# Layer-output copy into U moved from the Vector queue to the Scalar queue of the pipelined tile loop

A Trainium2 kernel in raw Bass, reviewed for correctness before it was run.

## The reference

~~~python
import numpy as np
import jax
import jax.numpy as jnp
def _softmax(x, axis=-1):
    return jax.nn.softmax(x, axis=axis)
def _gelu(x):
    return jax.nn.gelu(x, approximate=True)
def _silu(x):
    return jax.nn.silu(x)
def _sigmoid(x):
    return jax.nn.sigmoid(x)
def _layernorm(x, axis=-1, eps=1e-05):
    m = jnp.mean(x, axis=axis, keepdims=True)
    v = jnp.var(x, axis=axis, keepdims=True)
    return (x - m) / jnp.sqrt(v + eps)
def _scatter_add(tgt, idx, src, axis=0):
    return tgt.at[idx].add(src)
def _segment_sum(src, seg, n):
    return jax.ops.segment_sum(src, seg, n)
kernel_name = 'mk_vit_tower_cls_d1_tok_img4096_r4_efc593'
def setup_inputs(seed: int=0):
    np.random.seed(seed)
    _w = jnp.asarray
    def _rec_inputs():
        import jax
        import jax.numpy as jnp
        _rk = jax.random.key(seed)
        x = -0.00348982 + 0.707501 * jax.random.normal(jax.random.fold_in(_rk, 1), (64, 128, 64, 2), jnp.float32)
        cls_tok = 0.02 * jax.random.normal(jax.random.fold_in(_rk, 5), (1, 1, 1024), jnp.float32)
        return (x, cls_tok)
    x, cls_tok = _rec_inputs()
    def _L0_tok_setup():
        import jax, jax.numpy as jnp
        import numpy as np
        H, N, S, CH, LEN = (128, 64, 128, 1, 1024)
        def _s4d_kernel(log_dt, C, B, inv_A_real, A_imag, L):
            dt = jnp.exp(log_dt)
            Cc = C[..., 0] + 1j * C[..., 1]
            Bc = B[..., 0] + 1j * B[..., 1]
            A = -jnp.exp(inv_A_real) + 1j * A_imag
            rep = H // A.shape[0]
            A = jnp.tile(A, (rep, 1))
            Bc = jnp.tile(Bc, (rep, 1))
            dtA = A * dt[:, None]
            Cc = Bc[None, :, :] * Cc
            Cc = Cc * (jnp.exp(dtA) - 1.0) / A
            ell = jnp.arange(L, dtype=jnp.float32)
            V = jnp.exp(dtA[:, :, None] * ell)
            K = 2.0 * jnp.einsum('chn,hnl->chl', Cc, V).real
            return K.astype(jnp.float32)
        key = jax.random.key(seed)
        k1, k2 = jax.random.split(key, 2)
        log_dt = jax.random.uniform(k1, (H,), minval=float(np.log(0.001)), maxval=float(np.log(0.1))).astype(jnp.float32)
        inv_A_real = jnp.full((S, N), float(np.log(0.5)), dtype=jnp.float32)
        A_imag = jnp.tile((np.pi * jnp.arange(N, dtype=jnp.float32))[None, :], (S, 1))
        B = jnp.stack([jnp.ones((S, N), jnp.float32), jnp.zeros((S, N), jnp.float32)], axis=-1)
        C = (jax.random.normal(k2, (CH, H, N, 2)) * 0.5 ** 0.5).astype(jnp.float32)
        return {'log_dt': log_dt, 'C': C, 'B': B, 'inv_A_real': inv_A_real, 'A_imag': A_imag, 'L': LEN}
    _L0_tok_all = _L0_tok_setup()
    _L0_tok_in = {k: v for k, v in _L0_tok_all.items() if k in ('log_dt', 'B', 'inv_A_real', 'A_imag')}
    del _L0_tok_all
    def _L0_attn_setup():
        import jax, jax.numpy as jnp
        import numpy as np
        HID = 1024
        DM = 128
        DIN = 2 * DM
        DST = 16
        HD = 64
        NH = DIN // HD
        DCONV = 7
        CONV_DIM = DIN + 2 * DST
        DIN_PROJ = 2 * DIN + 2 * DST + 2 * NH
        SEQ, BATCH = (512, 4)
        def _causal_conv(x, w, b):
            y = jax.lax.conv_general_dilated(jnp.transpose(x, (0, 2, 1)), w, (1,), [(DCONV - 1, 0)], feature_group_count=CONV_DIM, dimension_numbers=('NCH', 'OIH', 'NCH'))
            return jnp.transpose(y, (0, 2, 1)) + b
        def _ssm_scan(x, dt, A, B, C):
            dA = jnp.exp(dt * A)
            dBx = dt[..., None] * x
            def step(h, t):
                dA_t, dBx_t, B_t, C_t = t
                h = dA_t[:, :, None, None] * h + dBx_t[..., None] * B_t[:, None, None, :]
                y = jnp.einsum('bhpn,bn->bhp', h, C_t)
                return (h, y)
            h0 = jnp.zeros((x.shape[0], NH, HD, DST), x.dtype)
            _, ys = jax.lax.scan(step, h0, (jnp.moveaxis(dA, 1, 0), jnp.moveaxis(dBx, 1, 0), jnp.moveaxis(B, 1, 0), jnp.moveaxis(C, 1, 0)))
            return jnp.moveaxis(ys, 0, 1)
        def _hydra(u, in_w, conv_w, conv_b, dt_bias, A_log, D, fcD_w, norm_w, out_w):
            b, l, _ = u.shape
            zxbcdt = u @ in_w.T
            z = zxbcdt[..., :DIN]
            xBC = zxbcdt[..., DIN:DIN + CONV_DIM]
            dt2 = zxbcdt[..., DIN + CONV_DIM:]
            dt_fw = jax.nn.softplus(dt2[..., :NH] + dt_bias)
            dt_bw = jax.nn.softplus(jnp.flip(dt2[..., NH:], 1) + dt_bias)
            xBC = jax.nn.silu(_causal_conv(xBC, conv_w, conv_b))
            xs = xBC[..., :DIN]
            Bm = xBC[..., DIN:DIN + DST]
            Cm = xBC[..., DIN + DST:]
            A = -jnp.exp(A_log)
            x4 = xs.reshape(b, l, NH, HD)
            y_fw = _ssm_scan(x4, dt_fw, A, Bm, Cm).reshape(b, l, DIN)
            y_bw = jnp.flip(_ssm_scan(jnp.flip(x4, 1), dt_bw, A, jnp.flip(Bm, 1), jnp.flip(Cm, 1)).reshape(b, l, DIN), 1)
            zero = jnp.zeros((b, 1, DIN), u.dtype)
            y = jnp.concatenate([zero, y_fw[:, :-1]], 1) + jnp.concatenate([y_bw[:, 1:], zero], 1)
            y = y + xs * jnp.repeat(xs @ fcD_w.T + D, HD, axis=-1)
            yz = y * jax.nn.silu(z)
            y = yz * jax.lax.rsqrt(jnp.mean(jnp.square(yz), -1, keepdims=True) + 1e-05) * norm_w
            return y @ out_w.T
        key = jax.random.key(seed)
        ks = jax.random.split(key, 12)
        rn = lambda k, shape, s=0.02: jax.random.normal(k, shape, jnp.float32) * s
        dt = jnp.exp(jax.random.uniform(ks[5], (NH,), jnp.float32, np.log(0.001), np.log(0.1)))
        return dict(x=jax.random.normal(ks[0], (SEQ, BATCH, HID), jnp.float32), w_down=rn(ks[1], (DM, HID)), b_down=jnp.zeros((DM,), jnp.float32), w_up=rn(ks[2], (HID, DM)), b_up=jnp.zeros((HID,), jnp.float32), gate1=jnp.asarray(0.6, jnp.float32), hy_in_w=rn(ks[3], (DIN_PROJ, DM)), hy_conv_w=rn(ks[4], (CONV_DIM, 1, DCONV), 0.2), hy_conv_b=jnp.zeros((CONV_DIM,), jnp.float32), hy_dt_bias=jnp.log(jnp.expm1(dt)), hy_A_log=jnp.log(jax.random.uniform(ks[6], (NH,), jnp.float32, 1.0, 16.0)), hy_D=jnp.ones((NH,), jnp.float32), hy_fcD_w=rn(ks[7], (NH, DIN)), hy_norm_w=jnp.ones((DIN,), jnp.float32), hy_out_w=rn(ks[8], (DM, DIN)))
    _L0_attn_all = _L0_attn_setup()
    _L0_attn_in = {k: v for k, v in _L0_attn_all.items() if k in ('w_down', 'b_down', 'w_up', 'b_up', 'gate1', 'hy_in_w', 'hy_conv_w', 'hy_conv_b', 'hy_dt_bias', 'hy_A_log', 'hy_D', 'hy_fcD_w', 'hy_norm_w', 'hy_out_w')}
    del _L0_attn_all
    def _L0_ffn_setup():
        import jax, jax.numpy as jnp
        import numpy as np
        SCALING = 32.0 / 16.0
        key = jax.random.key(seed)
        ks = jax.random.split(key, 7)
        B, T, D, O, R, E = (4, 512, 1024, 1024, 16, 8)
        x = jax.random.normal(ks[0], (B, T, D), dtype=jnp.float32)
        base_W = jax.random.normal(ks[1], (O, D), dtype=jnp.float32) * D ** (-0.5)
        base_b = jax.random.normal(ks[2], (O,), dtype=jnp.float32) * 0.01
        router_W = jax.random.normal(ks[3], (2 * E - 1, D), dtype=jnp.float32) * D ** (-0.5)
        router_b = jax.random.normal(ks[4], (2 * E - 1,), dtype=jnp.float32) * 0.01
        A = jax.random.normal(ks[5], (E, R, D), dtype=jnp.float32) * D ** (-0.5)
        Bm = jax.random.normal(ks[6], (E, O, R), dtype=jnp.float32) * R ** (-0.5)
        assigned_idx = 0
        others = [i for i in range(E) if i != assigned_idx]
        expert_map = jnp.array([assigned_idx] * E + others, dtype=jnp.int32)
        return {'x': x, 'base_W': base_W, 'base_b': base_b, 'router_W': router_W, 'router_b': router_b, 'A': A, 'B': Bm, 'expert_map': expert_map}
    _L0_ffn_all = _L0_ffn_setup()
    _L0_ffn_in = {k: v for k, v in _L0_ffn_all.items() if k in ('base_W', 'base_b', 'router_W', 'router_b', 'A', 'B', 'expert_map')}
    del _L0_ffn_all
    return {'x': x, 'cls_tok': cls_tok, 'L0_tok_log_dt': _L0_tok_in['log_dt'], 'L0_tok_B': _L0_tok_in['B'], 'L0_tok_inv_A_real': _L0_tok_in['inv_A_real'], 'L0_tok_A_imag': _L0_tok_in['A_imag'], 'L0_attn_w_down': _L0_attn_in['w_down'], 'L0_attn_b_down': _L0_attn_in['b_down'], 'L0_attn_w_up': _L0_attn_in['w_up'], 'L0_attn_b_up': _L0_attn_in['b_up'], 'L0_attn_gate1': _L0_attn_in['gate1'], 'L0_attn_hy_in_w': _L0_attn_in['hy_in_w'], 'L0_attn_hy_conv_w': _L0_attn_in['hy_conv_w'], 'L0_attn_hy_conv_b': _L0_attn_in['hy_conv_b'], 'L0_attn_hy_dt_bias': _L0_attn_in['hy_dt_bias'], 'L0_attn_hy_A_log': _L0_attn_in['hy_A_log'], 'L0_attn_hy_D': _L0_attn_in['hy_D'], 'L0_attn_hy_fcD_w': _L0_attn_in['hy_fcD_w'], 'L0_attn_hy_norm_w': _L0_attn_in['hy_norm_w'], 'L0_attn_hy_out_w': _L0_attn_in['hy_out_w'], 'L0_ffn_base_W': _L0_ffn_in['base_W'], 'L0_ffn_base_b': _L0_ffn_in['base_b'], 'L0_ffn_router_W': _L0_ffn_in['router_W'], 'L0_ffn_router_b': _L0_ffn_in['router_b'], 'L0_ffn_A': _L0_ffn_in['A'], 'L0_ffn_B': _L0_ffn_in['B'], 'L0_ffn_expert_map': _L0_ffn_in['expert_map']}
def reference(x, cls_tok, L0_tok_log_dt, L0_tok_B, L0_tok_inv_A_real, L0_tok_A_imag, L0_attn_w_down, L0_attn_b_down, L0_attn_w_up, L0_attn_b_up, L0_attn_gate1, L0_attn_hy_in_w, L0_attn_hy_conv_w, L0_attn_hy_conv_b, L0_attn_hy_dt_bias, L0_attn_hy_A_log, L0_attn_hy_D, L0_attn_hy_fcD_w, L0_attn_hy_norm_w, L0_attn_hy_out_w, L0_ffn_base_W, L0_ffn_base_b, L0_ffn_router_W, L0_ffn_router_b, L0_ffn_A, L0_ffn_B, L0_ffn_expert_map):
    import jax
    import jax.numpy as jnp
    def _L0_tok_ref(log_dt, C, B, inv_A_real, A_imag, L):
        import jax, jax.numpy as jnp
        import numpy as np
        H, N, S, CH, LEN = (128, 64, 128, 1, 1024)
        def _s4d_kernel(log_dt, C, B, inv_A_real, A_imag, L):
            dt = jnp.exp(log_dt)
            Cc = C[..., 0] + 1j * C[..., 1]
            Bc = B[..., 0] + 1j * B[..., 1]
            A = -jnp.exp(inv_A_real) + 1j * A_imag
            rep = H // A.shape[0]
            A = jnp.tile(A, (rep, 1))
            Bc = jnp.tile(Bc, (rep, 1))
            dtA = A * dt[:, None]
            Cc = Bc[None, :, :] * Cc
            Cc = Cc * (jnp.exp(dtA) - 1.0) / A
            ell = jnp.arange(L, dtype=jnp.float32)
            V = jnp.exp(dtA[:, :, None] * ell)
            K = 2.0 * jnp.einsum('chn,hnl->chl', Cc, V).real
            return K.astype(jnp.float32)
        return _s4d_kernel(log_dt, C, B, inv_A_real, A_imag, L)
    def _L0_attn_ref(x, w_down, b_down, w_up, b_up, gate1, hy_in_w, hy_conv_w, hy_conv_b, hy_dt_bias, hy_A_log, hy_D, hy_fcD_w, hy_norm_w, hy_out_w):
        import jax, jax.numpy as jnp
        import numpy as np
        HID = 1024
        DM = 128
        DIN = 2 * DM
        DST = 16
        HD = 64
        NH = DIN // HD
        DCONV = 7
        CONV_DIM = DIN + 2 * DST
        DIN_PROJ = 2 * DIN + 2 * DST + 2 * NH
        SEQ, BATCH = (512, 4)
        def _causal_conv(x, w, b):
            y = jax.lax.conv_general_dilated(jnp.transpose(x, (0, 2, 1)), w, (1,), [(DCONV - 1, 0)], feature_group_count=CONV_DIM, dimension_numbers=('NCH', 'OIH', 'NCH'))
            return jnp.transpose(y, (0, 2, 1)) + b
        def _ssm_scan(x, dt, A, B, C):
            dA = jnp.exp(dt * A)
            dBx = dt[..., None] * x
            def step(h, t):
                dA_t, dBx_t, B_t, C_t = t
                h = dA_t[:, :, None, None] * h + dBx_t[..., None] * B_t[:, None, None, :]
                y = jnp.einsum('bhpn,bn->bhp', h, C_t)
                return (h, y)
            h0 = jnp.zeros((x.shape[0], NH, HD, DST), x.dtype)
            _, ys = jax.lax.scan(step, h0, (jnp.moveaxis(dA, 1, 0), jnp.moveaxis(dBx, 1, 0), jnp.moveaxis(B, 1, 0), jnp.moveaxis(C, 1, 0)))
            return jnp.moveaxis(ys, 0, 1)
        def _hydra(u, in_w, conv_w, conv_b, dt_bias, A_log, D, fcD_w, norm_w, out_w):
            b, l, _ = u.shape
            zxbcdt = u @ in_w.T
            z = zxbcdt[..., :DIN]
            xBC = zxbcdt[..., DIN:DIN + CONV_DIM]
            dt2 = zxbcdt[..., DIN + CONV_DIM:]
            dt_fw = jax.nn.softplus(dt2[..., :NH] + dt_bias)
            dt_bw = jax.nn.softplus(jnp.flip(dt2[..., NH:], 1) + dt_bias)
            xBC = jax.nn.silu(_causal_conv(xBC, conv_w, conv_b))
            xs = xBC[..., :DIN]
            Bm = xBC[..., DIN:DIN + DST]
            Cm = xBC[..., DIN + DST:]
            A = -jnp.exp(A_log)
            x4 = xs.reshape(b, l, NH, HD)
            y_fw = _ssm_scan(x4, dt_fw, A, Bm, Cm).reshape(b, l, DIN)
            y_bw = jnp.flip(_ssm_scan(jnp.flip(x4, 1), dt_bw, A, jnp.flip(Bm, 1), jnp.flip(Cm, 1)).reshape(b, l, DIN), 1)
            zero = jnp.zeros((b, 1, DIN), u.dtype)
            y = jnp.concatenate([zero, y_fw[:, :-1]], 1) + jnp.concatenate([y_bw[:, 1:], zero], 1)
            y = y + xs * jnp.repeat(xs @ fcD_w.T + D, HD, axis=-1)
            yz = y * jax.nn.silu(z)
            y = yz * jax.lax.rsqrt(jnp.mean(jnp.square(yz), -1, keepdims=True) + 1e-05) * norm_w
            return y @ out_w.T
        x_init = x
        h = x @ w_down.T + b_down
        h = jnp.transpose(h, (1, 0, 2))
        h = jax.nn.gelu(h, approximate=False)
        xmid = h
        hp = (hy_in_w, hy_conv_w, hy_conv_b, hy_dt_bias, hy_A_log, hy_D, hy_fcD_w, hy_norm_w, hy_out_w)
        h = _hydra(h, *hp)
        h = _hydra(h, *hp)
        alpha = jax.nn.sigmoid(gate1)
        h = alpha * xmid + (1.0 - alpha) * h
        h = xmid + h
        h = h @ w_up.T + b_up
        return x_init + jnp.transpose(h, (1, 0, 2))
    def _L0_ffn_ref(x, base_W, base_b, router_W, router_b, A, B, expert_map):
        import jax, jax.numpy as jnp
        import numpy as np
        SCALING = 32.0 / 16.0
        E = A.shape[0]
        base_out = jnp.einsum('btd,od->bto', x, base_W) + base_b
        logits = jnp.einsum('btd,nd->btn', x, router_W) + router_b
        probs = jax.nn.softmax(logits, axis=-1)
        topk_p, topk_i = jax.lax.top_k(probs, E)
        mapped = expert_map[topk_i]
        onehot = (mapped[..., None] == jnp.arange(E)).astype(x.dtype)
        w = jnp.einsum('btk,btke->bte', topk_p, onehot)
        h = jnp.einsum('btd,erd->bter', x, A)
        lora = jnp.einsum('bter,eor->bto', h * w[..., None], B) * SCALING
        return base_out + lora
    h = _L0_tok_ref(L0_tok_log_dt, x, L0_tok_B, L0_tok_inv_A_real, L0_tok_A_imag, 1024)
    h = jnp.concatenate([jnp.broadcast_to(cls_tok, (h.shape[0], 1, h.shape[2])), h], axis=1)
    h = h + _L0_attn_ref(_layernorm(h, axis=-1), L0_attn_w_down, L0_attn_b_down, L0_attn_w_up, L0_attn_b_up, L0_attn_gate1, L0_attn_hy_in_w, L0_attn_hy_conv_w, L0_attn_hy_conv_b, L0_attn_hy_dt_bias, L0_attn_hy_A_log, L0_attn_hy_D, L0_attn_hy_fcD_w, L0_attn_hy_norm_w, L0_attn_hy_out_w)
    h = h + _L0_ffn_ref(_layernorm(h, axis=-1), L0_ffn_base_W, L0_ffn_base_b, L0_ffn_router_W, L0_ffn_router_b, L0_ffn_A, L0_ffn_B, L0_ffn_expert_map)
    return h
_drawn_inputs = setup_inputs
def setup_inputs(seed=0):
    import zlib
    import numpy as np
    out = dict(_drawn_inputs(seed))
    spreads = {'L0_tok_inv_A_real': (-0.6931471824645996, 0.2),
     'L0_attn_b_down': (0.0, 0.285),
     'L0_attn_b_up': (0.0, 0.1),
     'L0_attn_hy_conv_b': (0.0, 0.669),
     'L0_attn_hy_D': (1.0, 0.6),
     'L0_attn_hy_norm_w': (1.0, 0.6)}
    factors = {'L0_attn_hy_in_w': 4.988,
     'L0_attn_hy_conv_w': 8.0,
     'L0_attn_hy_dt_bias': 8.0,
     'L0_attn_hy_A_log': 8.0,
     'L0_attn_hy_fcD_w': 8.0,
     'L0_attn_hy_out_w': 5.183,
     'L0_ffn_base_b': 8.0,
     'L0_ffn_router_b': 7.275}
    for name, (base, spread) in spreads.items():
        noise = np.random.default_rng([zlib.crc32(name.encode()), seed]).standard_normal(out[name].shape)
        drawn = base * np.exp(spread * noise) if base else spread * noise
        out[name] = jnp.asarray(drawn.astype(out[name].dtype))
    for name, factor in factors.items():
        out[name] = (out[name] * factor).astype(out[name].dtype)
    return out
~~~

## The kernel before

This version passed the check below.

Parts that the change does not touch are left out, as marked.

~~~python
from contextlib import ExitStack
import numpy as np
import concourse.bass as bass
from concourse import mybir
F32 = mybir.dt.float32
F32R = mybir.dt.float32r
I32 = mybir.dt.int32
ALU = mybir.AluOpType
ACT = mybir.ActivationFunctionType
AX = mybir.AxisListType
P = 128
PI = float(np.pi)
EPS = 1e-5
ROUND = float(1.5 * 2 ** 23)
TURN = 6.283185
LOG1P = tuple(2.0 * c for c in (1.0000000039603822, 0.3333315734222377, 0.20012455115301675, 0.1398030151610831,
                                0.14089167577571976))
class Step:
    def __init__(self, sem, per, unit=1):
        self.sem, self.per, self.unit = sem, per, unit
    def after(self, eng, n, j=None):
        if isinstance(n, int) and n < 0:
# ... lines 23 to 25 left out
def build(nc, x, cls_tok, log_dt, tok_B, inv_A_real, A_imag, w_down, b_down, w_up, b_up, gate1, in_w,
          conv_w, conv_b, dt_bias, A_log, hy_D, fcD_w, norm_w, out_w, base_W, base_b, router_W, router_b,
          lora_A, lora_B, expert_map, out, pairs=64):
    CS, NHT, NST, _ = x.shape
    DM, HID = w_down.shape
    KC = HID // P
    DIN = out_w.shape[1]
    NH = A_log.shape[0]
    HD = DIN // NH
    DST = (conv_w.shape[0] - DIN) // 2
    TAPS = conv_w.shape[2]
    NE, RK, _ = lora_A.shape
    NR = router_W.shape[0]
    FW = HID + P + NR + 1
    HALF = HID // 2
    BCP = 48
    BIAS_ROWS, BIAS_LO = 64, 32
    TILES = pairs + 1
    CLS = pairs
    with ExitStack() as keep:
        def sb(name, shape, dt=F32, ctx=None):
            return (ctx or keep).enter_context(nc.sbuf_tensor(name, shape, dt))
        def sem(name):
            return keep.enter_context(nc.semaphore(name))
# ... lines 50 to 82 left out
        TP, TQ, TJR, TJI = slice(0, 16), slice(16, 32), slice(32, 48), slice(51, 67)
        TSR, TSI, NTAB = slice(48, 51), slice(67, 70), 70
        TCOS, TSIN = slice(32, 51), slice(51, 70)
        tables = nc.dram_tensor("tables", (NHT // 2, P, 2, NTAB), F32, kind="Internal").ap()
        T = sb("T", [P, 2, HID])
        HB = sb("HB", [P, 2, HID])
        Mt = sb("Mt", [P, 2 * NH, CS])
        GF = sb("GF", [P, 2, CS])
        GB = sb("GB", [P, 2, CS])
        U = sb("U", [P, 2, 2, P])
        banks = [keep.enter_context(nc.psum_tensor(f"bank{i}", [P, 512], F32)) for i in range(8)]
        with ExitStack() as tmp:
# ... lines 95 to 97 left out
            NS = len(stage)
# ... lines 99 to 130 left out
            HCH = 16
# ... lines 132 to 141 left out
            def tsem(name):
                return tmp.enter_context(nc.semaphore(name))
# ... lines 144 to 181 left out
            RING, SMALL_JOBS, PER_CHUNK = 4, 7, 3
            NSMALL, CHUNKS = 25, NHT // HCH
# ... lines 184 to 224 left out
            def _(pool):
# ... lines 226 to 266 left out
                TT = pool.tensor_tensor
# ... lines 268 to 394 left out
            def _(dve):
# ... lines 396 to 400 left out
                TT, TS, STT = dve.tensor_tensor, dve.tensor_scalar, dve.scalar_tensor_tensor
                V = {n: t[:, :] for n, t in v.items()}
# ... lines 403 to 462 left out
                NL = 35
# ... lines 464 to 524 left out
        XM = sb("XM", [P, P])
        carried = nc.dram_tensor("carried", (TILES, P, HID + P), F32, kind="Internal").ap()
        H0 = sb("H0", [P, HID])
        XHT = sb("XHT", [P, KC, P])
        XI = sb("XI", [P, 2, P])
        TB = sb("TB", [P, 2, 2, NTAB])
        XSW = sb("XSW", [P, NST, 2])
        XTC = sb("XTC", [P, 2, 2, CS])
        W = sb("W", [P, 2, 4, CS])
        WI = sb("WI", [P, 2, 3, CS])
        VB = sb("VB", [P, 2, 16, 16])
# ... lines 536 to 541 left out
        CX = sb("CX", [P, 2, 4, CS])
        CB = sb("CB", [BCP, 4, CS])
        XS = sb("XS", [P, 2 * 4 * CS])
        BT = sb("BT", [DST, 4 * CS])
        CT = sb("CT", [DST, 4 * CS])
        SZ = sb("SZ", [P, 512])
        SQ = sb("SQ", [P, 256])
        RF = sb("RF", [P, 2, 2 * NH, CS], F32R)
        RB = sb("RB", [P, 2, 2 * NH, CS], F32R)
        AS = sb("AS", [P, 2, 2, 2, NH], F32R)
        CR = sb("CR", [BCP, 4, CS])
        CM = sb("CM", [BCP, 3, 4, CS])
        NM1 = sb("NM1", [P, 1])
        NM2 = sb("NM2", [P, 1])
        GTS = sb("GTS", [P, 2, P], F32R)
        HWS = sb("HWS", [P, 2, P], F32R)
        EX = sb("EX", [P, 2 * NH, CS])
        NB = sb("NB", [P, 2 * NH, CS])
        NF = sb("NF", [P, 2 * NH, CS])
        YT = NF
        XD = sb("XD", [P, 2 * NH, HD])
        GT = sb("GT", [P, P])
        SP16 = {n: sb("sp_" + n, [P, 2, 2, NH]) for n in ("x", "a", "u", "z", "w", "p", "dt", "aa")}
        DD = sb("DD", [P, 2 * NH])
        SSQ = sb("SSQ", [P, 2])
        MS = sb("MS", [P, 2])
        RS = sb("RS", [P, 2])
# ... lines 569 to 572 left out
        XHI = sb("XHI", [P, 2, KC, P], F32R)
        XLO = sb("XLO", [P, 2, KC, P], F32R)
        LG = sb("LG", [P, NR])
        NM = sb("NM", [P, 1])
        EL = sb("EL", [P, NR])
        SE = sb("SE", [P, 1])
        RE = sb("RE", [P, 1])
        P8 = sb("P8", [P, 8])
        PQ = sb("PQ", [P, NR])
        PW = sb("PW", [P, NE, NR])
        WE = sb("WE", [P, NE])
        HW = sb("HW", [P, P])
# ... lines 585 to 587 left out
        bT = banks[4]
        bX, bY, bZ = banks[5], banks[6], banks[7]
        FC0 = 4 * CS + 16
        NCONV, NDT, NSM = 2 * (TAPS - 1), 13, 8
        per = dict(cls_in=(1, 16), xswap=1, xt=1, xtc=1, wr=1, wi=2, wsum=1, v1=1, v2=1, vsum=1,
                   km=2, hev=4, st1=4, rs1=1, sd1=1, nm1=1, xh1=1, tt=1, tr1=2, xte=2, down=1, gelu=1,
                   pin=3, xms=1, conv0=4, conv=NCONV, cbm=TAPS - 1, cbc=TAPS - 1, dtc=NDT, asp=2, edt=1, xs=3, sz=1, trx=1, gram=1, xse=1,
                   rf=2, rb=2, seg=1, ex=1, g4=2, dd=1, nf=1, nb=1, ns=1, mm=1, xd=1, yy=1, y1=1, yz=1, sq=2,
                   ms=1, rs=1, yn=2, tyn=1, yte=1, outp=1, u2=1, gt=1, gth=1, gtl=1,
                   fetched=(2, 16), upb=(1, 16), baseb=(1, 16), up=2, h1=2, st2=4, rs2=1, nm2=1, xh2=1, tr2=2, xhi=2, xlo=2,
                   rt=1, sm=NSM, se=1, hw=1, trh=1, hwe=1, hwl=1, o=2, fin=2)
        S = {}
# ... lines 600 to 627 left out
        LOOP_FROM, LOOP_TO, LAST = 8, CLS - 2, TILES + 5
# ... lines 629 to 637 left out
        with nc.Block() as block:
            @block.sync
            def _(sp):
                def body(i, p):
# ... lines 642 to 651 left out
                    if active(i, 3, TILES):
# ... lines 653 to 655 left out
                        apart(sp)
                        wait(sp, i - 4, gt=1)
                        apart(sp)
                        inc(sp.dma_start(T2[:, :], src[:, 0:HID]), "fetched")
# ... lines 660 to 694 left out
            def _(pool):
                def body(i, p):
                    A, A1, D, E = active(i, 0, CLS), active(i, 0, TILES), active(i, 4, TILES), active(i, 5, TILES)
                    H, G = active(i, 1, TILES + 2), active(i, 2, TILES + 2)
# ... lines 699 to 809 left out
            def _(act):
                def copy(dst, src, name, scale=1.0):
                    inc(act.activation(dst, src, ACT.Copy, scale=scale), name)
                def body(i, p):
                    A, A1 = active(i, 0, CLS), active(i, 0, TILES)
                    D, E = active(i, 4, TILES), active(i, 5, TILES)
                    H, G = active(i, 1, TILES + 2), active(i, 2, TILES + 2)
                    q, r, td, te = i - 1, i - 2, i - 4, i - 5
                    def conv_first(c):
                        if H:
                            wait(act, q, pin=1 if c < 2 else 2)
                            wait(act, q - 1, trx=1, gram=1)
                            if c < 2:
# ... lines 823 to 825 left out
                            else:
                                src = bY[0:BCP, 0:256].rearrange("p (g t) -> p g t", g=4)
                                inc(act.activation(CB[:, :, :], src, ACT.Identity, bias=cbb[:, 0:1],
                                                   scale=cwb[:, TAPS - 1:TAPS]), "conv0")
                    def keep_bc():
                        if H:
                            wait(act, q, pin=2)
                            wait(act, q - 1, cbm=TAPS - 1)
                            copy(CR[:, :, :], bY[0:BCP, 0:256].rearrange("p (g t) -> p g t", g=4), "conv0")
                    def scale_bc(s):
                        if H:
# ... lines 837 to 841 left out
                            k = TAPS - 1 - s
                            copy(CM[:, s % 3, :, 0:CS], CR[:, :, :], "cbm", scale=cwb[:, k:k + 1])
                    def norm_y(a):
                        if G:
                            wait(act, r, rs=1)
                            ya = v3(XD[:, :, :].rearrange("p a b -> p (a b)"), 256)[:, a, :]
                            inc(act.activation(ya, ya, ACT.Copy, scale=RS[:, a:a + 1]), "yn")
                    def norm_1():
                        if A1:
                            wait(act, i, nm1=1, rs1=1)
                            wait(act, i - 1, tr1=2)
                            inc(act.activation(H0[:, :], T[:, p, :], ACT.Identity, bias=NM1[:, 0:1], scale=RS1[:, 0:1]), "xh1")
                    def norm_2():
                        if D:
                            wait(act, td, nm2=1, rs2=1, h1=2)
                            inc(act.activation(T2[:, :], HB[:, p, :], ACT.Identity, bias=NM2[:, 0:1], scale=RS2[:, 0:1]), "xh2")
                    def gated_hi():
                        if D:
                            wait(act, td, gt=1)
                            wait(act, td - 1, up=2)
                            copy(GTS[:, 0, :], GT[:, :], "gth")
                    def keep_x():
                        if A:
                            wait(act, i, xt=1)
                            wait(act, i - 1, wr=1, wi=2)
                            copy(XTC[:, :, :, :].rearrange("p a b c -> p (a b c)"), bK[:, 0:256], "xtc")
                    def keep_xs():
                        if G:
                            wait(act, r, trx=1)
                            wait(act, r - 1, xd=1)
                            copy(XS[:, :], bX[:, :], "xse")
                    def exp_decays():
                        if G:
                            wait(act, r, seg=1)
                            inc(act.activation(EX[:, :, :].rearrange("p a b -> p (a b)"), bZ[:, :], ACT.Exp), "ex")
                    def keep_h(b, h):
                        if A:
                            wait(act, i, km=b + 1)
                            wait(act, i - 2, xh1=1)
                            wait_carry(act, i - 2, p)
                            copy(T[CS * b:CS * (b + 1), p, HALF * h:HALF * (h + 1)], bK[CS * h:CS * (h + 1), :], "hev")
                    def exp_router():
                        if E:
                            wait(act, te, sm=2)
                            wait(act, te - 1, sm=NSM)
                            inc(act.activation(EL[:, :], LG[:, :], ACT.Exp, bias=NM[:, 0:1], accum_out=SE[:, 0:1]), "se")
                    def squares(a):
                        if G:
                            wait(act, r, yz=1)
                            wait(act, r - 1, ms=1)
                            if a:
                                wait(act, r, sq=1)
                            inc(act.activation(SQ[:, :], v3(XD[:, :, :].rearrange("p a b -> p (a b)"), 256)[:, a, :],
                                               ACT.Square, accum_out=SSQ[:, a:a + 1]), "sq")
                    def keep_y():
                        if G:
                            wait(act, r, tyn=1, mm=1)
                            wait(act, r - 1, outp=1)
                            copy(YT[:, :, :].rearrange("p a b -> p (a b)"), bZ[:, :], "yte")
                    def keep_w():
                        if E:
                            wait(act, te, trh=1)
                            wait(act, te - 1, o=2)
                            copy(HWS[:, 0, :], bR[:, 256:384], "hwe", scale=2.0)
                    def exp_dt():
                        if H:
                            wait(act, q, dtc=2)
                            inc(act.activation(SP16["u"][:, :, :, :], SP16["a"][:, :, :, :], ACT.Exp), "edt")
                    def silu_z():
                        if H:
                            wait(act, q, pin=3)
                            wait(act, r, yz=1)
                            inc(act.activation(SZ[:, :], bZ[:, :], ACT.Silu), "sz")
                    def keep_turned(g):
                        if A1:
                            wait(act, i, tr1=g + 1)
                            wait(act, i - 1, down=1)
                            copy(XHT[:, 4 * g:4 * g + 4, :], v3(bT[:, :], P), "xte")
                    def silu_x():
                        if H:
                            wait(act, q, conv=NCONV)
                            cx = CX[:, :, :, :].rearrange("p a b c -> p (a b c)")
                            inc(act.activation(cx, cx, ACT.Silu), "xs")
                    def silu_bc(k):
                        if H:
                            wait(act, q, cbc=TAPS - 1)
                            wait(act, r, gram=1)
                            n = slice(32 * k, 32 * k + DST)
                            inc(act.activation((BT, CT)[k][:, :], CB[n, :, :].rearrange("p b c -> p (b c)"), ACT.Silu), "xs")
                    def split_hi(g):
                        if D:
                            wait(act, td, tr2=g + 1)
                            wait(act, td - 2, o=2)
                            copy(XHI[:, p, 4 * g:4 * g + 4, :], v3(bT[:, :], P), "xhi")
                    def gelu():
                        if A1:
                            wait(act, i, down=1)
                            wait(act, i - 2, pin=3)
                            wait_carry(act, i - 2, p)
                            inc(act.activation(U[:, p, 0, :], bK[:, 0:P], ACT.Gelu, bias=bdn[:, 0:1]), "gelu")
                    keep_x()
                    keep_xs()
                    exp_decays()
                    keep_h(0, 0)
                    keep_h(0, 1)
                    squares(0)
                    squares(1)
                    conv_first(0)
                    conv_first(1)
                    norm_y(0)
                    norm_y(1)
                    keep_h(1, 0)
                    keep_h(1, 1)
                    keep_y()
                    exp_router()
                    gated_hi()
                    conv_first(2)
                    keep_bc()
                    scale_bc(1)
                    exp_dt()
                    scale_bc(2)
                    scale_bc(3)
                    norm_1()
                    scale_bc(4)
                    scale_bc(5)
                    scale_bc(6)
                    keep_turned(0)
                    silu_z()
                    keep_w()
                    norm_2()
                    keep_turned(1)
                    silu_x()
                    split_hi(0)
                    silu_bc(0)
                    silu_bc(1)
                    split_hi(1)
                    gelu()
                iterations(act, body)
            @block.vector
            def _(dve):
                TT, TS, STT = dve.tensor_tensor, dve.tensor_scalar, dve.scalar_tensor_tensor
                def body(i, p):
                    A, A1 = active(i, 0, CLS), active(i, 0, TILES)
                    D, E = active(i, 4, TILES), active(i, 5, TILES)
                    H, G = active(i, 1, TILES + 2), active(i, 2, TILES + 2)
                    q, r, td, te = i - 1, i - 2, i - 4, i - 5
                    xd = XD[:, :, :].rearrange("p a b -> p (a b)")
                    def conv(s, c):
                        if H:
                            if s == 1:
                                wait(dve, q, conv0=2)
                            else:
                                wait(dve, q, conv=2 * (s - 2) + c + 1)
                            src = bX[:, :].rearrange("p (c g t) -> p c g t", c=2, g=4)[:, c]
                            k = TAPS - 1 - s
                            inc(STT(CX[:, c, :, s:CS], src[:, :, 0:CS - s], cw[:, c, k:k + 1], CX[:, c, :, s:CS],
                                    ALU.mult, ALU.add), "conv")
                    def softplus(j):
                        if not H:
                            return
                        f = {n: t[:, :, :, :] for n, t in SP16.items()}
                        if j > 0:
                            wait(dve, q, dtc=j)
                        if j == 0:
                            wait(dve, q, conv0=4)
                            wait(dve, q - 1, nb=1)
                            ins = TT(f["x"], bY[:, 256:272].rearrange("p (a d h) -> p d a h", a=2, d=2),
                                     dtb[:, :].unsqueeze(1).unsqueeze(1).broadcast_to([P, 2, 2, NH]), ALU.add)
                        elif j == 1:
                            wait(dve, q - 1, edt=1)
                            ins = STT(f["a"], f["x"], -1.0, f["x"], ALU.mult, ALU.min)
                        elif j == 2:
# ... lines 1014 to 1054 left out
                    def gram(d):
                        if G:
                            wait(dve, r, gram=1)
                            wait(dve, r - 1, nb=1, nf=1)
                            gr = bY[:, 0:2 * CS].rearrange("p (a c) -> p a c", a=2)
                            if d == 0:
                                ins = TT(GF[:, :, 1:CS], gr[:, :, 0:CS - 1],
                                         m_lt[:, 1:CS].unsqueeze(1).broadcast_to([P, 2, CS - 1]), ALU.mult)
                            else:
                                ins = TT(GB[:, :, 0:CS - 1], gr[:, :, 1:CS],
                                         m_gt[:, 0:CS - 1].unsqueeze(1).broadcast_to([P, 2, CS - 1]), ALU.mult)
                            inc(ins, "g4")
                    def skip_scale():
                        if G:
                            wait(dve, r, gram=1)
                            wait(dve, r - 1, xd=1)
                            inc(TT(DD[:, :].rearrange("p (a h) -> p a h", a=2), v3(bY[:, FC0:FC0 + 2 * NH], NH),
                                   Dbc[:, :].unsqueeze(1).broadcast_to([P, 2, NH]), ALU.add), "dd")
                    def gram_forth():
                        if G:
                            wait(dve, r, g4=2)
                            wait(dve, r - 1, outp=1, mm=1)
                            dtF = SP16["dt"][:, 0, :, :].unsqueeze(3).broadcast_to([P, 2, NH, CS])
                            inc(TT(NF[:, :, :].rearrange("p (a h) t -> p a h t", a=2),
                                   GF[:, :, :].unsqueeze(2).broadcast_to([P, 2, NH, CS]), dtF, ALU.mult), "nf")
                    def gram_sum():
                        if G:
                            wait(dve, r, nf=1, nb=1)
                            inc(TT(NF[:, :, :], NF[:, :, :], NB[:, :, :], ALU.add), "ns")
                    def mix_matrix():
                        if G:
                            wait(dve, r, ns=1, ex=1)
                            wait(dve, r - 1, yy=1)
                            inc(TT(Mt[:, :, :], NF[:, :, :], EX[:, :, :], ALU.mult), "mm")
                    def add_skip():
                        if G:
                            wait(dve, r, yy=1, xd=1)
                            inc(TT(xd, bX[:, :], xd, ALU.add), "y1")
                    def times_z():
                        if G:
                            wait(dve, r, y1=1, sz=1)
                            inc(TT(xd, xd, SZ[:, :], ALU.mult), "yz")
                    def mean_square():
                        if G:
                            wait(dve, r, sq=2)
                            wait(dve, r - 1, rs=1)
                            inc(TS(MS[:, :], SSQ[:, :], 1.0 / DIN, EPS, ALU.mult, ALU.add), "ms")
                    def gated_lo():
                        if D:
                            wait(dve, td, gth=1)
                            inc(TT(GTS[:, 1, :], GT[:, :], GTS[:, 0, :].bitcast(F32), ALU.subtract), "gtl")
                    def weighted_lo():
                        if E:
                            wait(dve, te, hwe=1)
                            inc(STT(HWS[:, 1, :], bR[:, 256:384], 2.0, HWS[:, 0, :].bitcast(F32), ALU.mult, ALU.subtract), "hwl")
                    def layer_out():
                        if G:
                            wait(dve, r, outp=1)
                            wait(dve, r - 1, pin=3)
                            inc(dve.tensor_copy(U[:, p, 1, :], bY[:, 0:P]), "u2")
                    def router(j):
                        if not E:
                            return
                        if j:
                            wait(dve, te, sm=j)
                        if j == 0:
                            wait(dve, te, rt=1)
                            wait(dve, te - 1, se=1)
                            inc(TT(LG[:, :], bR[:, P:P + NR], rbias[:, :], ALU.add), "sm")
                        elif j == 1:
                            wait(dve, te - 1, se=1)
                            inc(dve.tensor_reduce(NM[:, :], LG[:, :], AX.X, ALU.max, negate=True), "sm")
                        elif j == 2:
                            wait(dve, te, se=1)
                            inc(dve.reciprocal(RE[:, :], SE[:, :]), "sm")
                        elif j == 3:
                            apart(dve)
                            inc(dve.max(P8[:, :], EL[:, :]), "sm")
                        elif j == 4:
                            apart(dve)
                            inc(dve.match_replace(PQ[:, :], P8[:, :], EL[:, :], 0.0), "sm")
                        elif j == 5:
                            inc(TT(PQ[:, :], EL[:, :], PQ[:, :], ALU.subtract), "sm")
                        elif j == 6:
                            inc(TT(PW[:, :, :], onehot[:, :, :], PQ[:, :].unsqueeze(1).broadcast_to([P, NE, NR]),
                                   ALU.mult), "sm")
                        elif j == 7:
                            inc(dve.tensor_reduce(WE[:, :], PW[:, :, :], AX.X, ALU.add), "sm")
                        elif j == 8:
                            wait(dve, te - 1, trh=1)
                            inc(STT(HW[:, :].rearrange("p (e r) -> p e r", e=NE), bR[:, 0:P].rearrange("p (e r) -> p e r", e=NE),
                                    RE[:, 0:1], WE[:, :].unsqueeze(2).broadcast_to([P, NE, RK]), ALU.mult, ALU.mult), "hw")
                    def stats_1(j):
                        if not A1:
                            return
                        if j < 2:
                            if isinstance(i, int) and i == CLS:
                                dve.wait_ge(S["cls_in"].sem, 16)
                            else:
                                wait(dve, i, hev=4)
                            inc(dve.bn_stats(ST1[:, j, :], T[:, p, HALF * j:HALF * (j + 1)]), "st1")
                        elif j == 2:
                            wait(dve, i, st1=2)
                            wait(dve, i - 1, nm1=1)
                            apart(dve)
                            inc(dve.bn_aggr(MV1[:, :], ST1[:, :, :].rearrange("p a b -> p (a b)")), "st1")
                        else:
                            wait(dve, i, st1=3)
                            inc(TS(VE1[:, :], MV1[:, 1:2], EPS, None, ALU.add), "st1")
                    def shift_1():
                        if A1:
                            wait(dve, i, rs1=1)
                            wait(dve, i - 1, xh1=1, tt=1)
                            inc(STT(NM1[:, :], MV1[:, 0:1], -1.0, RS1[:, 0:1], ALU.mult, ALU.mult), "nm1")
                    def gated_a():
# ... lines 1170 to 1172 left out
                    def gated_b():
                        if D:
                            wait(dve, td, xms=1)
                            wait(dve, r, outp=1)
                            wait(dve, td - 1, gth=1, gtl=1)
                            inc(STT(GT[:, :], bY[:, P:2 * P], be1[:, 0:1], XM[:, :], ALU.mult, ALU.add), "gt")
                    def residual(h):
                        if D:
# ... lines 1181 to 1197 left out
                    def shift_2():
                        if D:
                            wait(dve, td, rs2=1)
                            wait(dve, td - 1, xh2=1)
                            inc(STT(NM2[:, :], MV2[:, 0:1], -1.0, RS2[:, 0:1], ALU.mult, ALU.mult), "nm2")
                    def split_lo(g):
                        if D:
                            wait(dve, td, xhi=g + 1)
                            wait(dve, td - 2, o=2)
                            ks = slice(4 * g, 4 * g + 4)
                            inc(TT(XLO[:, p, ks, :], v3(bT[:, :], P), XHI[:, p, ks, :].bitcast(F32), ALU.subtract), "xlo")
                    def decays_forth(part):
                        if H:
                            wait(dve, q, asp=part + 1)
                            wait(dve, r, seg=1)
                            inc(TT(RF[:, part, :, :], m_lt[:, :].unsqueeze(1).broadcast_to([P, 2 * NH, CS]),
                                   decays(0, part), ALU.mult), "rf")
                    def split_decays(part):
                        if H:
                            if part == 0:
                                wait(dve, q, dtc=NDT)
                                wait(dve, r, rb=2, rf=2)
                                inc(dve.tensor_copy(AS[:, 0], SP16["aa"][:, :, :, :]), "asp")
                            else:
                                wait(dve, q, asp=1)
                                inc(TT(AS[:, 1], SP16["aa"][:, :, :, :], AS[:, 0].bitcast(F32), ALU.subtract), "asp")
                    def final(h):
                        if E:
                            wait(dve, te, o=h + 1, baseb=1)
                            c = slice(HALF * h, HALF * (h + 1))
                            inc(TT(HB[:, 1 - p, c], bO[h][:, :], HB[:, 1 - p, c], ALU.add), "fin")
                    kernel_p()
                    gram(0)
                    gram(1)
                    kernel_sum()
                    gram_forth()
                    gram_sum()
                    mix_matrix()
                    shift_real()
                    skip_scale()
                    shift_sum()
                    add_skip()
                    times_z()
                    mean_square()
                    conv(1, 0)
                    conv(1, 1)
                    conv(2, 0)
                    conv(2, 1)
                    conv(3, 0)
                    conv(3, 1)
                    stats_1(0)
                    gated_a()
                    router(0)
                    stats_1(1)
                    router(1)
                    layer_out()
                    gated_b()
                    stats_1(2)
                    conv(4, 0)
                    router(2)
                    gated_lo()
                    stats_1(3)
                    router(3)
                    conv(4, 1)
                    conv(5, 0)
                    router(4)
                    router(5)
                    softplus(0)
                    softplus(1)
                    residual(0)
                    router(6)
                    softplus(2)
                    shift_1()
                    softplus(3)
                    router(7)
                    stats_2(0)
                    residual(1)
                    softplus(4)
                    stats_2(1)
                    softplus(5)
                    softplus(6)
                    conv(5, 1)
                    stats_2(2)
                    softplus(7)
                    softplus(8)
                    router(8)
                    softplus(9)
                    softplus(10)
                    softplus(11)
                    stats_2(3)
                    conv(6, 0)
                    softplus(12)
                    shift_2()
                    conv(6, 1)
                    split_decays(0)
                    weighted_lo()
                    split_decays(1)
                    decays_forth(0)
                    decays_forth(1)
                    split_lo(0)
                    final(0)
                    final(1)
                    split_lo(1)
                iterations(dve, body)
            @block.tensor
            def _(pe):
                mm, tr = pe.matmul, pe.transpose
                def body(i, p):
                    A, A1 = active(i, 0, CLS), active(i, 0, TILES)
                    D, E = active(i, 4, TILES), active(i, 5, TILES)
                    H, G = active(i, 1, TILES + 2), active(i, 2, TILES + 2)
# ... lines 1309 to 1408 left out
                    def project_x():
                        if H:
                            u_ready()
                            wait(pe, r, y1=1)
                            for c in range(2):
                                ins = mm(bX[:, 256 * c:256 * (c + 1)], wx[:, P * c:P * (c + 1)], u, start=True, stop=True)
                            inc(ins, "pin")
                    def project_bc():
                        if H:
                            wait(pe, min(q, TILES - 1) if isinstance(i, int) else q, gelu=1)
                            wait(pe, r, u2=1)
                            wait(pe, td, gt=1)
                            for a in range(2):
                                mm(bY[:, 256 + 8 * a:264 + 8 * a], U[:, 1 - p, a, :], wbc[:, BCP:BCP + 2 * NH],
                                   start=True, stop=True)
                            inc(mm(bY[0:BCP, 0:256], wbc[:, 0:BCP], u, start=True, stop=True), "pin")
                    def project_z():
                        if H:
                            u_ready()
                            wait(pe, r, yte=1)
                            for a in range(2):
                                ins = mm(bZ[:, 256 * a:256 * (a + 1)], U[:, 1 - p, a, :], wz[:, :], start=True, stop=True)
                            inc(ins, "pin")
                    def u_ready():
                        wait(pe, min(q, TILES - 1) if isinstance(i, int) else q, gelu=1)
                        wait(pe, r - 1, u2=1)
                    def turn_xs():
                        if G:
# ... lines 1437 to 1442 left out
                    def grams():
                        if G:
                            wait(pe, r, dtc=1, xs=3, conv=NCONV)
                            for a in range(2):
                                for c in range(2):
                                    mm(bY[:, FC0 + NH * a:FC0 + NH * (a + 1)],
                                       CX[:, c, 2 * a:2 * a + 2, :].rearrange("p g t -> p (g t)"),
                                       fcT[:, c, :], start=(c == 0), stop=(c == 1))
                            for a in range(2):
                                for b in range(2):
                                    c = slice(P * a + CS * b, P * a + CS * (b + 1))
                                    ins = mm(bY[CS * b:CS * (b + 1), CS * a:CS * (a + 1)], BT[:, c], CT[:, c],
                                             start=True, stop=True)
                            inc(ins, "gram")
# ... lines 1457 to 1484 left out
                    def project_out():
                        if G:
                            wait(pe, r, yte=1, g4=2, dd=1)
                            yt = YT[:, :, :].rearrange("p a b -> p (a b)")
                            for c in range(2):
                                ins = mm(bY[:, 0:256], owT[:, c, :], yt[:, 256 * c:256 * (c + 1)], start=(c == 0), stop=(c == 1))
                            inc(ins, "outp")
                    grams()
                    turn_xs()
# ... lines 1494 to 1537 left out
                UP, TURN_A, TURN_D = range(3)
                iterations(pe, body)
_INS = ["x", "cls_tok", "L0_tok_log_dt", "L0_tok_B", "L0_tok_inv_A_real", "L0_tok_A_imag", "L0_attn_w_down",
# ... lines 1541 to 1544 left out
def kernel(**inputs):
# ... lines 1546 to 1549 left out
    for name in _INS:
# ... lines 1551 to 1554 left out
        args.append(nc.dram_tensor(f"in_{name}", a.shape, mybir.dt.from_np(a.dtype), kind="ExternalInput").ap())
    steps, rows, states, _ = inputs["x"].shape
    shape = (steps, rows + 1, inputs["cls_tok"].shape[-1])
    args.append(nc.dram_tensor("out_0", shape, F32, kind="ExternalOutput").ap())
# ... lines 1559 to 1562 left out
~~~

## The change

The change takes the copy of the first Hydra layer's output, `bY[:, 0:P]` to `U[:, p, 1, :]`, off the heavily loaded Vector queue and puts it on the Scalar queue, just after `gated_hi()` and before `conv_first(2)`. The copy keeps its waits on `outp` and `pin` and still raises `u2`. It gains a wait on `gt`, so that Scalar and Vector do not read the `bY` bank together. Vector then goes straight from `router(1)` to `gated_b()`.

~~~diff
--- before.py
+++ after.py
@@ -897,8 +897,15 @@
                         if G:
                             wait(act, r, tyn=1, mm=1)
                             wait(act, r - 1, outp=1)
                             copy(YT[:, :, :].rearrange("p a b -> p (a b)"), bZ[:, :], "yte")
+                    def layer_out():
+                        if G:
+                            wait(act, r, outp=1)
+                            wait(act, r - 1, pin=3)
+                            if D:
+                                wait(act, td, gt=1)
+                            copy(U[:, p, 1, :], bY[:, 0:P], "u2")
                     def keep_w():
                         if E:
                             wait(act, te, trh=1)
                             wait(act, te - 1, o=2)
@@ -954,8 +961,9 @@
                     keep_h(1, 1)
                     keep_y()
                     exp_router()
                     gated_hi()
+                    layer_out()
                     conv_first(2)
                     keep_bc()
                     scale_bc(1)
                     exp_dt()
@@ -1106,13 +1114,8 @@
                     def weighted_lo():
                         if E:
                             wait(dve, te, hwe=1)
                             inc(STT(HWS[:, 1, :], bR[:, 256:384], 2.0, HWS[:, 0, :].bitcast(F32), ALU.mult, ALU.subtract), "hwl")
-                    def layer_out():
-                        if G:
-                            wait(dve, r, outp=1)
-                            wait(dve, r - 1, pin=3)
-                            inc(dve.tensor_copy(U[:, p, 1, :], bY[:, 0:P]), "u2")
                     def router(j):
                         if not E:
                             return
                         if j:
@@ -1249,9 +1252,8 @@
                     gated_a()
                     router(0)
                     stats_1(1)
                     router(1)
-                    layer_out()
                     gated_b()
                     stats_1(2)
                     conv(4, 0)
                     router(2)
~~~

## The check

The check is the build for the chip, then a run in the instruction-level simulator with its race detector on. The run must end, and the outputs must be finite and agree with the reference within bounds. The ways it can end:

A. it passes
B. a data race: two accesses to the same memory (SBUF, PSUM or DRAM) that nothing orders, a PSUM bank conflict among them
C. a semaphore race: a wait that different increments can meet, or an increment or clear that is not ordered with a wait and can change what the wait sees
D. deadlock or hang: instructions wait on each other for ever, whether the build finds the cycle, the simulator stops, or the run times out
E. NaN or inf turns up in an output or on the way
F. wrong values: finite, but they differ from the reference by more than the check allows
G. a read of memory that was never written or still holds another tile's data, or an access out of bounds
H. the build refuses the kernel: no space, an operand or instruction that the hardware rules do not allow, or a check of the builder such as low-precision accumulation
I. the chip stops the program with an error

## The review, before the run

**PSUM bank `bY`, the main risk.** `project_out` writes `bY[:, 0:256]`. After that, `gated_b` on Vector reads `bY[:, P:2 * P]` and `layer_out`, now on Scalar, reads `bY[:, 0:P]`. Both cover all partitions of one bank. The Trainium skill's PSUM page counts two engines reading one bank and quadrant together as a collision, even at disjoint columns. The new `if D: wait(act, td, gt=1)` closes this, because `gt` is raised by `gated_b` itself.

D is false while G is true only at i = 2 and 3. G runs for i = 2..TILES+3 and D for i = 4..TILES+3. At i = 2 and 3 `gated_b` issues nothing, so there is nothing to collide with.

**Other readers and writers of `bY`.**
- `gram(0)`, `gram(1)` and `skip_scale` on Vector finish before `outp`, since `project_out` waits `g4=2, dd=1`.
- `project_bc`, the next visible PE writer, waits `wait(pe, r, u2=1)` and `wait(pe, td, gt=1)`, so both reads are over.
- `softplus(0)` reads `bY[:, 256:272]` only after `conv0=4`. Scalar raises that after `pin=2`, which follows `u2`.
- The next `grams` waits `dtc=1` and follows `project_bc` on PE.
- At i = TILES+3, H is off and no later `grams` runs.

**PE losing knowledge of Vector through `u2`.** `u2` used to imply that Vector had passed `router(1)`. With D on, `gt` still implies it. At i = 2 and 3 the visible PE writes carry their own waits: `project_x` waits `y1`, `project_z` waits `yte`, and `project_bc` inherits `g4` and `dd` through `outp`.

**Vector losing its `outp` wait.** `gated_b` has its own `wait(dve, r, outp=1)`. `gram_forth` waits `outp` of r-1 before it reuses NF, which is also YT. No visible Vector step relied on the wait inside `layer_out`.

**Slot reuse in U.** At trip i the copy writes slot p. That slot was last read at trip i-1 by the projections of tile i-2, which is r. The explicit wait names only `pin=3` of r-1. However, Scalar already waited `pin=3` of that same tile in `silu_z` at trip i-1, and `outp` of r comes later in PE order than those reads. At trip i+1, `u_ready` waits `u2` of its own r-1, which is i-2, the right tile. `gelu` writes `U[:, p, 0, :]`, which is disjoint.

**Semaphore counts.** `u2=1` per tile stays one increment per G trip, all from Scalar and none from Vector. At i = 2 the `pin` wait has a negative index, which `Step.after` treats specially. `pin` exists for tiles up to TILES+1 and r-1 reaches TILES. The new `gt` wait stands only under D, so td is at most TILES-1. No count is unreachable.

**Deadlock.** Scalar now blocks in `layer_out` on `outp`, which needs `yte` from `keep_y`, earlier in the same queue, and `g4`/`dd`, early on Vector. Before the change Scalar already blocked at the next step, `conv_first(2)`, on `pin=2`, which needs `u2` and hence `outp`. No PE work ahead of `project_out` can therefore need later Scalar work.

`u2` now also sits behind `exp_router` and `gated_hi`. The first needs `router(1)`, which already preceded the old copy on Vector. The second needs `gt`, which `project_bc` already waited for, and `up=2` of td-1, a tile handled one trip earlier. At i = TILES+3, where H is off, the PE order is the same and nothing new closes a cycle.

**Operands and numerics.** U and `bY` are fp32. `copy` is `ACT.Copy` with scale 1.0, already used from PSUM to SBUF in this loop. The ScalarE page lists copy as filler in every table set, so no table is missing. Shapes are [128, 128] on both sides. `D`, `td`, `r` and `p` are all defined in the Scalar body.

**Least trusted place.** The omitted PE lines. A hidden `bY` writer ordered only by `gt` would once have been safe, because the copy preceded `gated_b` on Vector, and would now race with Scalar. The visible map of `bY` (grams, fc at 272, `project_out`, `project_bc`) leaves little reason to expect one.

A 0.91, B 0.04, C 0.01, D 0.02, E 0.003, F 0.007, G 0.003, H 0.005, I 0.002

Forecast: A

## The result

The version passed the check.

## An earlier try

An earlier version of this change failed with a data race:

~~~text
PsumBankConflict: PSUM bank conflict (core 0): Activation READ(bank6) and the earlier DVE READ(bank6) both use PSUM bank 6, partitions 0-31, and nothing orders them: the earlier instruction is DVE instruction #325 and engine Activation is only synchronized with DVE instructions through #315. Two engines may not access one 2048-byte PSUM bank within the same 32-partition quadrant at the same time, reads included and whether or not their bytes overlap (here partitions 0-127 on DVE and 0-127 on Activation): the bank is one single-ported RAM per partition and the hardware does not arbitrate. On trn2 the NEFF runs to completion and NRT reports TRAINIUM_NC_ERROR_TYPE_PSUM_COLLISION (NRT_EXEC_COMPLETED_WITH_ERR, code 1004), a colliding read can return corrupted data and a colliding Activation or DVE write is mostly dropped; measured for every pairing of a PE write, an Activation read or write and a DVE read or write in one block, clean across quadrants and across banks. Order the two with a semaphore wait, or put them on different banks. (neuron-cc's scheduler fences such pairs, in a pass concourse does not run; Tile serializes the accesses to each PSUM bank.)
[cut]
~~~

From that version to this one:

~~~diff
--- before.py
+++ after.py
@@ -896,18 +896,20 @@
                     def keep_y():
                         if G:
                             wait(act, r, tyn=1, mm=1)
                             wait(act, r - 1, outp=1)
                             copy(YT[:, :, :].rearrange("p a b -> p (a b)"), bZ[:, :], "yte")
                     def layer_out():
                         if G:
                             wait(act, r, outp=1)
                             wait(act, r - 1, pin=3)
+                            if D:
+                                wait(act, td, gt=1)
                             copy(U[:, p, 1, :], bY[:, 0:P], "u2")
                     def keep_w():
                         if E:
                             wait(act, te, trh=1)
                             wait(act, te - 1, o=2)
                             copy(HWS[:, 0, :], bR[:, 256:384], "hwe", scale=2.0)
                     def exp_dt():
                         if H:
                             wait(act, q, dtc=2)
@@ -953,20 +955,20 @@
                     squares(1)
                     conv_first(0)
                     conv_first(1)
                     norm_y(0)
                     norm_y(1)
                     keep_h(1, 0)
                     keep_h(1, 1)
                     keep_y()
                     exp_router()
+                    gated_hi()
                     layer_out()
-                    gated_hi()
                     conv_first(2)
                     keep_bc()
                     scale_bc(1)
                     exp_dt()
                     scale_bc(2)
                     scale_bc(3)
                     norm_1()
                     scale_bc(4)
                     scale_bc(5)
~~~

## Which parts matter

Each of these was run through the same check:

- the change without its part at lines 958 to 958 (from `conv_first(2)`) of the kernel before: deadlocked ("DeadlockException: Deadlock detected! / simulate(): machine quiescent with 18 timeline(s) still parked — deadlock: /   core 0 I-1509: parked on SemWait { wait: SyncWait { sync_type: semaphore, id: 164, ant_name: Some("cbm"), wait_mode: sem_ge_imm, wait_value: Some(7), wait_reg: None }, receive_overhead_ns: 35 }")
- the change without its part at lines 1110 to 1114 (from `def layer_out():`) of the kernel before: passed the check

## Why

**The `bY` bank is the place that decides.** `bY` is `banks[6]`, the bank in the earlier try's race report. Before the change, one queue made both reads after `project_out`: Vector ran `layer_out` on `bY[:, 0:P]` and later `gated_b` on `bY[:, P:2 * P]`. Queue order kept them apart, so a wait on `outp` was enough for each.

Once the copy sits on Scalar, `outp` releases both engines at the same time. Disjoint columns do not help. The tool text says two engines may not use one bank within the same quadrant at once, "reads included and whether or not their bytes overlap".

**The earlier try shows the slip.** It had `wait(act, r, outp=1)` and `wait(act, r - 1, pin=3)` but no `gt` wait, and it called `layer_out()` ahead of `gated_hi()`. The report named an Activation read and an earlier DVE read, #325, with Activation synchronized only through #315.

By reading, #325 is the read in `gated_b`. The reads in `gram` and `skip_scale` are covered, because `project_out` waits `g4=2, dd=1` before it raises `outp`. The previous trip's `softplus(0)` stands before those reads on Vector. The part of the report printed above names neither the source line nor the trip.

**What orders the pair now.** `gated_b` raises `gt`. Scalar has that count before its copy from two places: `gated_hi()`, now earlier in the same queue, with `wait(act, td, gt=1)`, and the new wait under `if D:`. When D is off, `gated_b` issues nothing, so skipping the wait is sound.

By reading, either place alone would order the two reads. Each edit by itself was not run.

**The later direction.** After the copy, Vector's next read of `bY` in the same trip is `softplus(0)`. It waits `conv0=4`, whose last two increments come from `conv_first(2)` and `keep_bc`, both behind the copy on Scalar. PE overwrites `bY` in `project_bc` only after `wait(pe, r, u2=1)` and `wait(pe, td, gt=1)`.

**The call on Scalar is now the only source of `u2`.** Without it the kernel deadlocked, with one timeline parked on `cbm` for value 7. In code order on Scalar, the missing call would stand before `conv_first(2)`, which stands before `keep_bc` and `scale_bc(1)`. On PE, `project_bc` waits `u2` of r before it raises the second `pin` count.

The first trip with G on is i = 2, where r = 0 and q = 1. No `u2` comes for tile 0, so `project_bc` stays blocked. `conv_first(2)` then lacks `pin=2`, and `scale_bc(1)` behind it never runs. TAPS is 7, so tile 0 gives six `cbm` counts, and the seventh would be the first of tile 1. This fits the printed value. The message does not name the engine of the parked instruction.

**The call causes no deadlock of its own.** The copy needs `outp`, which needs `yte` from `keep_y`, earlier on Scalar. It also needs `gt` under D, which `gated_hi` already waited for. Right after it, `conv_first(2)` needed `u2` through `pin=2` even before the change.

**Removing the Vector definition does no work.** With `def layer_out():` left in Vector, and its call gone, the kernel passed. The definition alone emits nothing.

**Not settled.** No run above shows whether the kernel got faster. The PE and Pool lines left out were judged only through the passing run.

## On a chip

The pass shows that semaphores order the `bY` accesses in the simulator; no chip run is shown. The Trainium skill's PSUM page says the hardware neither arbitrates nor stalls on a collision, so a chip run relies on `gt` and `u2` rising at completion, and the code attaches `u2` to the copying activation itself. Any gain in time from moving the copy is open, since nothing shown measures it.

## The review in hindsight

The forecast was right. The deciding step was "The new `if D: wait(act, td, gt=1)` closes this, because `gt` is raised by `gated_b` itself", together with the check that `gated_b` is silent when D is off. The earlier try, which lacked that wait and called the copy before `gated_hi()`, failed on exactly this bank.

One small gap remains. The review credits only the new wait for the ordering. It mentions `gated_hi` only under deadlock, yet `gated_hi()` stands before `layer_out()` on Scalar and already waits for the same count, so the call's position protects the bank as well.

The deadlock argument, that `conv_first(2)` already needed `u2` through `pin=2`, agrees with the run that left the call out.

## What to carry to other kernels

When an instruction moves to another engine, list every access to the same PSUM bank that its old queue ordered for free, reads included and disjoint columns included, and find a semaphore for each. A wait on the common producer releases both readers together and does not order them with each other. Check that the moved instruction still raises its semaphore once per tile, because its consumers stop for ever if the call is lost. Look also at the new queue position, since an earlier instruction there may already hold the needed wait.
